# A change to a kernel

A Trainium2 kernel in raw Bass. Each change is traced through the code before it is run; then its result is given, and at the end why.

## The inputs

From the reference program:

~~~python
kernel_name = 'mk_flamingo_gated_d2_seqx_r8_64de3c'
~~~

The reference program's inputs, by name, type and shape:

~~~text
x: float32 [2, 256, 128]
ctx_1024: float32 [2, 512, 128]
g_xattn: float32 [2]
g_ffn: float32 [2]
L0_xattn_Wq: float32 [128, 128]
L0_xattn_bq: float32 [128]
L0_xattn_Wk: float32 [128, 128]
L0_xattn_bk: float32 [128]
L0_xattn_Wv: float32 [128, 128]
L0_xattn_bv: float32 [128]
L0_xattn_Wo: float32 [128, 128]
L0_xattn_bo: float32 [128]
L0_ffn_gate_w: float32 [8, 128]
L0_ffn_ln_w: float32 [128]
L0_ffn_ln_b: float32 [128]
L0_ffn_fc1s: float32 [8, 512, 128]
L0_ffn_b1s: float32 [8, 512]
L0_ffn_fc2s: float32 [8, 128, 512]
L0_ffn_b2s: float32 [8, 128]
L1_xattn_W_Q: float32 [128, 128]
L1_xattn_b_Q: float32 [128]
L1_xattn_W_K: float32 [128, 128]
L1_xattn_b_K: float32 [128]
L1_xattn_W_V: float32 [128, 128]
L1_xattn_b_V: float32 [128]
L1_xattn_W_O: float32 [128, 128]
L1_xattn_b_O: float32 [128]
L1_ffn_router_w: float32 [16, 128]
L1_ffn_gate_up_proj: float32 [16, 128, 256]
L1_ffn_down_proj: float32 [16, 128, 128]
L1_ffn_shared_gate_w: float32 [512, 128]
L1_ffn_shared_up_w: float32 [512, 128]
L1_ffn_shared_down_w: float32 [128, 512]
~~~

## The kernel

This version passes the check below. Parts that the changes do not touch are left out, as marked.

~~~python
from contextlib import ExitStack
import concourse.bass as bass
from concourse import mybir
P = 128
D = 128
NB = 2
SQ = 256
SK = 512
T = NB * SQ
NT = T // P
KC = SK // P
H = 16
DH = D // H
EPS = 1e-5
INV_E = 0.36787944117144233
SCALE = DH ** -0.5
E0 = 8
CAP0 = T // E0
FF0 = 512
FC0 = FF0 // P
PR0 = E0 * CAP0 // P
HE = 2 * E0
HT = T // 2
E1 = 16
F1 = 128
WIN = 128
LAST = T - WIN
PLACES = T + WIN
WIDE = PLACES + WIN
PC1 = T // P
MORE = T // WIN
SF = 512
SFC = SF // P
TERMS = [(i, j) for i in range(3) for j in range(3)]
NROW = len(TERMS) * DH
GH = 4
ZROW = 64
MROW = 96
KROWS = MROW + 2 * GH
HPE = 8
NG = H // GH
UNITS = NB * NG
C_VEC = 0
V_BQ, V_BK, V_BV, V_LNW, V_LNB, V_BQ1, V_BK1, V_BV1 = range(8)
C_B1 = 8
C_GATE = C_B1 + E0 * FC0
C_ROUT = C_GATE + E0
C_END = C_ROUT + E1
K_ID = 0
K_HE = K_ID + P
K_HS = K_HE + H
K_RANK = K_HS + H
K_WSEL = K_RANK + E1
K_TRI = K_WSEL + PR0 * 3 * E0
K_IOTA = K_TRI + P
K_ONE = K_IOTA + CAP0
K_END = K_ONE + P
LN_ORDER = [0, 1, 4, 2, 3]
def ln_done(k, i):
    return LN_ORDER.index(k) * NT + i + 1
ALU = mybir.AluOpType
ACT = mybir.ActivationFunctionType
AX_X = mybir.AxisListType.X
# ... lines 64 to 67 left out
def build(nc, x, small, consts, selq, onerows, gates, rows, ctxT, w0, w1, fc1T, fc2, b2, shGU, shD, gateup, down, kscr, qscr, out):
    with ExitStack() as ctx:
        def sb(name, shape, dt=F32):
            return ctx.enter_context(nc.sbuf_tensor(name, shape, dt))
        def sem(name):
            return ctx.enter_context(nc.semaphore(name))
        bank = ctx.enter_context(nc.psum_tensor("bank", [P, 8, 512], F32))
        kparts = kscr.rearrange("p k s -> (p k) s").rearrange("(j p) s -> j p s", j=3)
        krows = kscr.rearrange("p k s -> (p k) s").rearrange("(j d h) s -> j d h s", j=3, d=DH)
        qrows = nc.dram_tensor("q_rows", (3, DH, H, SQ), BF16).ap()
# ... lines 78 to 90 left out
        gateup_sb = fc2_sb[:].rearrange("p e f d -> p (e f d)").rearrange("p (e k) -> p e k", e=E1)
        ident = const_sb[:, K_ID:K_ID + P]
        def vec(n):
            return small_sb[:, C_VEC + n:C_VEC + n + 1]
        arena = sb("arena", [P, 6 * NT * SK])
        def at(pos, n, pattern, dt=F32, **k):
            v = arena[:, pos:pos + n]
            return (v.bitcast(dt) if dt is not F32 else v).rearrange(pattern, **k)
        def view(n, pattern, **k):
            return at(n * NT * SK, NT * SK, pattern, **k)
# ... lines 101 to 130 left out
        late = kpack[:].rearrange("p h s -> p (h s)").bitcast(F32)
        def late_view(at, n, pattern, dt=F32, **k):
            v = late[:, at:at + n]
            return (v.bitcast(dt) if dt is not F32 else v).rearrange(pattern, **k)
# ... lines 135 to 212 left out
        zT = late_view(1280, WIDE, "p s -> p s")
# ... lines 214 to 222 left out
        L = {n: sem("load_" + n) for n in ("x", "small", "const", "const_b", "gates", "rows", "ctx", "selq", "w0", "ctx_b", "w1", "fc1", "fc2",
                                           "b2", "sh", "gu", "down")}
        S = {n: sem(n) for n in (
# ... lines 226 to 239 left out
        LN_MV = sem("ln_meanvar")
        LN_RS = sem("ln_rstd")
        RES = sem("residual")
        LN_N = sem("ln_normed")
        FIRSTB = [6, 2, 3, 4]
        PACKB = [None, None, 2, 3, 4, 5, 2, 3]
        TAILT, TAILO = 7, (6, 7)
        SHB = [[2, 3, 4, 5], [0, 1, 2, 3]]
        SELB = [(6, 0), (6, 1), (7, 0), (7, 1)]
        SUMB = 4
        FINB = [2, 3, 6, 7]
        LGB = [1, 6]
        SCB = [6, 7, 0, 1]
        TURNB = [4, 5, 6, 7]
        KEPTB = 3
        block = ctx.enter_context(nc.Block())
        @block.sync
        def _(sp):
# ... lines 258 to 261 left out
            sp.dma_start(w1_sb[:], w1).then_inc(L["w1"], 16)
            sp.dma_start(rows_sb[:], rows.to_broadcast([P, 2, D])).then_inc(L["rows"], 16)
            sp.dma_start(selq_bf[:], selq).then_inc(L["selq"], 16)
            for half in range(2):
# ... lines 266 to 291 left out
        def _(pool):
# ... lines 293 to 300 left out
            def ln_rstd(k, i):
                pool.wait_ge(LN_MV, ln_done(k, i + 1))
                pool.tensor_scalar(rstd[:, k, i:i + 2].unsqueeze(2), meanvar[:, k, i:i + 2, 1:2], EPS, None, ALU.add)\
                    .then_inc(S["gchain"], 1)
                gc[0] += 1
                pool.wait_ge(S["gchain"], gc[0])
                pool.tensor_tensor(rstd[:, k, i:i + 2], rstd[:, k, i:i + 2], minus_half[:, i:i + 2], ALU.pow)\
                    .then_inc(LN_RS, 2)
            gc = [0]
            def link(ins):
                gc[0] += 1
                ins.then_inc(S["gchain"], 1)
                pool.wait_ge(S["gchain"], gc[0])
            def residual_bias(l, src):
                pool.wait_ge(S["tanh_done"], 1)
                pool.wait_ge(L["rows"], 16)
                link(pool.tensor_scalar(gbias[:, l, :], rows_sb[:, l, :], tanhg[:, l:l + 1], None, ALU.mult))
                if l:
                    pool.wait_ge(RES, (1 + 1) * NT)
                for i in range(NT):
                    pool.tensor_tensor(xb_sb[:, i, :], src[:, i, :], gbias[:, l, :], ALU.add).then_inc(S["xb"], 1)
# ... lines 322 to 335 left out
            def mean_gone_of(i):
                for k in (i, i + 1):
                    pool.wait_ge(LN_RS, ln_done(4, k))
                    pool.tensor_scalar(mean_gone[:, k:k + 1], meanvar[:, 4, k, 0:1], rstd[:, 4, k:k + 1], -1.0,
                                       ALU.mult, ALU.mult).then_inc(S["mean_gone_set"], 1)
            def keys_half(b):
                return slice(b * SK, (b + 1) * SK)
# ... lines 343 to 398 left out
            pool.iota(iota_places, [[1, T]], base=0, channel_multiplier=0,
                      allow_small_or_imprecise_dtypes=True).then_inc(S["iota_places_set"], 1)
            pool.memset(zT[:, PLACES:WIDE], 0.0).then_inc(S["iota_places_set"], 1)
            pool.wait_ge(S["half_set"], 3)
            def pair(b):
                return slice(2 * b, 2 * b + 2)
            def sigma_power(b):
                pool.wait_ge(S["mx16_sb"], b + 1)
                pool.tensor_tensor(sig[:, 0, pair(b)], inv_e[:, pair(b)], mx16[:, pair(b)], ALU.pow)\
                    .then_inc(S["sig_e"], 1)
            def rest_of(b):
                pool.wait_ge(S["zn_p1"], b + 1)
                pool.tensor_tensor(znr[:, pair(b), :], zn[:, pair(b), :], zn3[:, 0, pair(b), :], ALU.subtract)\
                    .then_inc(S["zn_r1"], 1)
            def last_part(b):
                pool.wait_ge(S["zn_p2"], b + 1)
                pool.wait_ge(S["zn_r1"], b + 1)
                pool.tensor_tensor(zn3[:, 2, pair(b), :], znr[:, pair(b), :], zn3[:, 1, pair(b), :], ALU.subtract)\
                    .then_inc(S["zn_p3"], 1)
# ... lines 418 to 427 left out
        def _(pe):
            def mm(o, lhsT, rhs, start=True, stop=True, **k):
                return pe.matmul(o, lhsT, rhs, start=start, stop=stop, **k)
            def transpose(o, src, n=P):
                return pe.transpose(o, src, ident[0:n, 0:n])
            def keep_running(n, at_bank):
                for _ in range(n):
                    mm(bank[:, at_bank, 0:T], zeros_bf[:], selq_bf[:].rearrange("p k h r -> p (k h r)")[:, 0:T])
            def normed0_turned(i):
                pe.wait_ge(LN_N, 0 * NT + i + 1)
                transpose(bank[:, 4 + i, 0:P], normed[0][:, i, :]).then_inc(S["nT0_ps"], 1)
            def keys0(b):
                mm(bank[:, b, :], w0_sb[:, 1, :], ctxT_sb[:, b * SK:(b + 1) * SK]).then_inc(S["k0_ps"], 1)
            def queries0(i):
                pe.wait_ge(S["nT0_sb"], i + 1)
                if i >= 2:
                    pe.wait_ge(S["q0_sb"], i - 1)
                mm(bank[:, 2 + i % 2, 0:P], w0_sb[:, 0, :], normedT[0][:, i, :]).then_inc(S["q0_ps"], 1)
            def scores0(i):
                pe.wait_ge(S["k0_sb"], i // 2 + 1)
                pe.wait_ge(S["q0_sb"], i + 1)
                mm(bank[:, 4 + i, :], q0T[:, i, :], k0[:, i // 2, :]).then_inc(S["sc0_ps"], 1)
# ... lines 450 to 453 left out
            def values0(b):
                for c in range(b * KC, (b + 1) * KC):
                    mm(bank[:, 2 + b, (c % KC) * P:(c % KC + 1) * P], ctxT_sb[:, c * P:(c + 1) * P],
                       w0_sb[:, 2, :]).then_inc(S["v0_ps"], 1)
# ... lines 458 to 473 left out
            def probs0_turned(i):
                pe.wait_ge(S["probs0_sb"], i + 1)
                if i >= 2:
                    pe.wait_ge(S["va0_sb"], KC * (i - 1))
                for c in range(KC):
                    ins = transpose(bank[:, i, c * P:(c + 1) * P], probs0[:, i, c * P:(c + 1) * P])
                ins.then_inc(S["p0T_ps"], 1)
            def weighted0(i):
                pe.wait_ge(S["p0T_sb"], i + 1)
                pe.wait_ge(S["va0_sb"], KC * (i // 2 + 1))
                for c in range(KC):
                    ins = mm(bank[:, 4 + i, 0:H * (DH + 1)], probs0T[:, i, c * P:(c + 1) * P],
                             va0[:, (i // 2) * KC + c, :, :], start=c == 0, stop=c == KC - 1)
                ins.then_inc(S["pv0_ps"], 1)
            def attention0_turned(i):
                pe.wait_ge(S["att0"], i + 1)
                transpose(bank[:, i, 0:P], att[0][:, i, :, :]).then_inc(S["attT0_ps"], 1)
            def project0(i):
                pe.wait_ge(S["attT0_sb"], i + 1)
                mm(bank[:, 4 + i, 0:D], attT[0][:, i, :], w0_sb[:, 3, :]).then_inc(S["o0_ps"], 1)
# ... lines 494 to 535 left out
            pe.wait_ge(S["edge_sb"], 1)
            transpose(bank[:, 6, 0:HE], edge[:].to_broadcast([HE, P]), HE).then_inc(S["edge_ps"], 1)
            def count_before(pb, mask, n):
                for i in range(NT):
                    o = bank[:, pb, i * n:(i + 1) * n]
                    for k in range(i):
                        mm(o, ones_bf[:], mask[:, k, :], start=k == 0, stop=False)
                    ins = mm(o, tri_bf[:], mask[:, i, :], start=i == 0)
                return ins
# ... lines 545 to 574 left out
            def first_layer(c):
                for u in range(2):
                    e = 2 * c + u
                    ins = mm(bank[u * CAP0:(u + 1) * CAP0, SCB[c], :], yT[:, e * CAP0:(e + 1) * CAP0], fc1T_sb[:, e, :])
                ins.then_inc(S["fc1_ps"], 1)
            def rows0_turned(c):
                if c == 2:
                    pe.wait_ge(S["rows0_act"], 1)
                else:
                    pe.wait_ge(S["rows0_sb"], min(c, 2) + 1)
                for f in range(FC0):
                    ins = transpose(bank[:, TURNB[c], f * P:(f + 1) * P], rows0[:, c, f * P:(f + 1) * P])
                ins.then_inc(S["rows0T_ps"], 1)
            def second_layer(c):
                pe.wait_ge(S["hidg_sb"], c + 1)
                for f in range(FC0):
                    for u in range(2):
                        ins = mm(bank[u * CAP0:(u + 1) * CAP0, 2 + c, 0:D], hidg[:, c, f, u, :],
                                 fc2_sb[:, 2 * c + u, f, :], start=f == 0, stop=f == FC0 - 1)
                ins.then_inc(S["fc2_ps"], 1)
# ... lines 595 to 620 left out
            def normed2_turned(i, at_bank, col):
                pe.wait_ge(LN_N, 2 * NT - 2 + i + 1)
                return transpose(bank[:, at_bank, col:col + P], normed[2][:, i, :])
# ... lines 624 to 633 left out
            def next_ring():
                n = ring[0]
                ring[0] += 1
                before = [k for k in range(n) if RING_BANK[k] == RING_BANK[n]]
                if not before:
                    pass
                elif RING[before[-1]][0] == "max":
                    pe.wait_ge(S["mrow_sb"], RING[before[-1]][1] + 1)
                else:
                    pe.wait_ge(S["ring_free"], READ[before[-1]])
                return RING_BANK[n]
            def pack_part(h, part, at_bank, col):
                pick = selq_bf if h < HPE else selq_up
                return mm(bank[0:NROW, at_bank, col:col + SQ], pick[:, part, h % HPE, :], q3[:, part, 0:SQ],
                          start=part == 0, stop=part == 2)
            def pack_q(pair):
                if PACKB[pair] == 5:
                    pe.wait_ge(S["q1_sb"], NT)
                elif pair - 4 >= 2:
                    pe.wait_ge(S["qpack_sb"], 2 * (pair - 4) + 2)
                else:
                    pe.wait_ge(S["qpack_sb"], FIRSTB.index(PACKB[pair]) + 1)
                for h in (2 * pair, 2 * pair + 1):
                    for part in range(3):
                        ins = pack_part(h, part, PACKB[pair], (h % 2) * SQ)
                ins.then_inc(S["qp_ps"], 2)
            def raw_scores(u, j, qt):
                b, g = divmod(u, NG)
                h = g * GH + j
                r = next_ring()
                mm(bank[:, r, :], qpack[0:NROW, b, h, qt * P:(qt + 1) * P], kpack[0:NROW, h, b * SK:(b + 1) * SK])\
                    .then_inc(S["ring_full"], 1)
            def max_rows(u):
                r = next_ring()
                pe.wait_ge(S["minus_max_set"], u + 1)
                for qt in range(2):
                    ins = mm(bank[MROW:KROWS, r, qt * P:(qt + 1) * P],
                             minus_max[:, u % 2, qt, :, :].rearrange("p k j -> p (k j)"), ident_bf[:])
                ins.then_inc(S["mrow_ps"], 1)
# ... lines 673 to 687 left out
            def weighted(u):
                b, g = divmod(u, NG)
                pe.wait_ge(S["probs1_sb"], (u + 1) * GH)
                if u >= 1:
                    pe.wait_ge(S["outT1_sb"], u)
                else:
                    pe.wait_ge(S["qpack_sb"], 1)
                for kc in range(KC):
                    for j in range(GH):
                        ins = mm(bank[32 * j:32 * j + 32, 6, 0:SQ], va1[:, b * KC + kc, g * GH + j, :],
                                 probs1[:, (u % 2) * GH + j, kc, :], start=kc == 0, stop=kc == KC - 1)
                ins.then_inc(S["pv1_ps"], 1)
            def out_rows(u):
                pe.wait_ge(S["outT1_sb"], u + 1)
                r = next_ring()
                for qt in range(2):
                    ins = transpose(bank[:, r, qt * P:(qt + 1) * P], outT1[:, u % 2, qt * P:(qt + 1) * P])
                ins.then_inc(S["ring_full"], 1)
            def shared_gate_up(f, b, k):
                ins = mm(bank[:, SHB[b][f], k * SQ:(k + 1) * SQ], shGU_sb[:, k, f * P:(f + 1) * P],
                         normedT[3][:, 2 * b:2 * b + 2, :].rearrange("p i t -> p (i t)"))
                if k == 1:
                    ins.then_inc(S["shg_ps"], 1)
            def logits1(i):
                pe.wait_ge(S["nT3_sb"], i + 1)
                mm(bank[:, LGB[i // 2], i * E1:(i + 1) * E1], normedT[3][:, i, :], small_sb[:, C_ROUT:C_ROUT + E1])\
                    .then_inc(S["lg1_ps"], 1)
# ... lines 715 to 721 left out
            for s in range(UNITS + 3):
                for j in range(GH):
# ... lines 724 to 763 left out
                    if (s, j) == FIRST_NORM:
                        for i in range(2):
                            pe.wait_ge(LN_N, 3 * NT - 2 + i + 1)
                            transpose(bank[:, 1, i * P:(i + 1) * P], normed[3][:, i, :]).then_inc(S["nT3_ps"], 1)
            def shared_down(i, *hidden):
                for f in hidden:
                    ins = mm(bank[:, SUMB, i * P:(i + 1) * P], shh[:, f, i * P:(i + 1) * P], shD_sb[:, f, :],
                             start=f == 0, stop=f == SFC - 1)
                return ins
            pe.wait_ge(S["ring_free"], READ[-1])
            for i in (2, 3):
# ... lines 775 to 777 left out
            for i in (2, 3):
                mm(bank[:, TAILO[i - 2], P:2 * P], attT[1][:, i, :], w1_sb[:, 3, :]).then_inc(S["o1_ps"], 1)
            for f in (1, 2, 3):
                for k in range(2):
                    shared_gate_up(f, 0, k)
            pe.wait_ge(S["shh_sb"], 3)
            shared_down(0, 0, 1)
            for i in (2, 3):
                pe.wait_ge(LN_N, 3 * NT - 2 + i + 1)
                transpose(bank[:, TAILT, (i - 2) * P:(i - 1) * P], normed[3][:, i, :]).then_inc(S["nT3_ps"], 1)
            pe.wait_ge(S["shh_sb"], SFC)
            shared_down(0, 2, 3)
            for i in (2, 3):
                logits1(i)
            gate_ps, up_ps, down_ps = (bank[:, b:b + 2, :].rearrange("p b n -> p (b n)") for b in (0, 6, 2))
            def no_window(at_bank):
                for w, n in ((0, T), (1, WIDE - T)):
                    mm(bank[:, at_bank + w, 0:n], zeros_bf[:], selq_bf[:].rearrange("p k h r -> p (k h r)")[:, 0:n])
            def gate_up(e, at):
                for k, o in ((0, gate_ps), (1, up_ps)):
                    ins = mm(o[:, bass.ds(at, WIN)], gateup_sb[:, e, k * F1:(k + 1) * F1], zT[:, bass.ds(at, WIN)])
                return ins
            def project(e, at):
                return mm(down_ps[:, bass.ds(at, WIN)], down_sb[:, e, :], hid1[:, bass.ds(at, WIN)])
            def routed(over):
                def general(one):
                    for e in range(E1):
                        for k in range(MORE):
                            n = e * MORE + k
                            one(e, pe.value_load(general_int[0:1, n:n + 1], min_val=0, max_val=PLACES))
                pe.wait_ge(S["shh_sb"], 2 * SFC)
                pe.wait_ge(S["sel1T_sb"], PC1)
                pe.wait_ge(L["gu"], 32)
                pe.wait_ge(S["zT_sb"], 2)
                gate_up(0, 0)
                pe.wait_ge(S["zT_sb"], 3)
                pe.wait_ge(S["zT_wrapped"], 1)
                pe.wait_ge(S["iota_places_set"], 3)
                for e in range(1, E1 - 1):
                    gate_up(e, first[e])
                if over:
                    pe.wait_ge(S["general_set"], 1)
                    general(gate_up)
                gate_up(E1 - 1, first[E1 - 1]).then_inc(S["gu_ps"], 1)
                shared_down(1, 0, 1, 2, 3)
                no_window(2)
                shared_down(2, 0)
                pe.wait_ge(L["down"], 16)
                pe.wait_ge(S["hid1_sb"], 2)
                for e in range(E1 - 1):
                    project(e, first[e])
                if over:
                    general(project)
                project(E1 - 1, first[E1 - 1]).then_inc(S["down_ps"], 1)
                shared_down(2, 1, 2, 3)
                pe.wait_ge(S["moe1T_sb"], 2)
                for c in range(PC1 + 1):
                    ins = transpose(bank[:, c // 3, (c % 3) * P:(c % 3 + 1) * P], moe1T[:, c * P:(c + 1) * P])
                ins.then_inc(S["moe1_ps"], 1)
                shared_down(3, 0, 1, 2, 3).then_inc(S["shd_ps"], 1)
                pe.wait_ge(S["moe1_sb"], 2)
                for i in range(NT):
                    for c in range(PC1):
                        ins = mm(bank[:, FINB[i], 0:D], sel1T[:, c, i * P:(i + 1) * P], moe1[:, c, :],
                                 start=c == 0, stop=c == PC1 - 1)
                    ins.then_inc(S["final_ps"], 1)
            shared_gate_up(0, 1, 0)
            shared_gate_up(0, 1, 1)
            pe.wait_ge(S["oh_sb"], 1)
            shared_gate_up(1, 1, 0)
            pe.wait_ge(S["oh_sb"], 2)
            for i in range(NT):
                cnt = mm(bank[:, 6, NT * E1:(NT + 1) * E1], ones_bf[:], oh[:, i, :],
                         start=i == 0, stop=i == NT - 1)
            cnt.then_inc(S["count_ps"], 1)
            count_before(7, oh, E1).then_inc(S["cum1_ps"], 1)
            shared_gate_up(1, 1, 1)
            for f in (2, 3):
                pe.wait_ge(S["shh_sb"], f - 1)
                for k in range(2):
                    shared_gate_up(f, 1, k)
            def gathered(at_bank, col, tokens, part):
                for i in range(NT):
                    ins = mm(bank[:, at_bank, col:col + tokens.stop - tokens.start], zn3[:, part, i, :], sel1[:, i, tokens],
                             start=i == 0 and part == 0, stop=i == NT - 1 and part == 2)
                return ins
            pe.wait_ge(S["shh_sb"], 3)
            for i in range(NT):
                pe.wait_ge(S["sel1_sb"], i + 1)
                for c, (at_bank, half) in enumerate(SELB):
                    o = half * T + i * P
                    ins = pe.transpose(bank[:, at_bank, :].bitcast(BF16)[:, o:o + P], sel1[:, i, c * P:(c + 1) * P], ident_bf[:])
            ins.then_inc(S["sel1T_ps"], 1)
            pe.wait_ge(S["shh_sb"], SFC)
            pe.wait_ge(S["zn_p1"], 2)
            gathered(5, 0, slice(0, T), 0)
            pe.wait_ge(S["zn_p2"], 2)
            gathered(5, 0, slice(0, T), 1)
            pe.wait_ge(S["zn_p3"], 2)
            gathered(5, 0, slice(0, T), 2).then_inc(S["zT_ps"], 1)
            pe.wait_ge(S["starts_set"], 1)
            _, (large, *first) = nc.values_load_multi_w_load_instructions(
                starts_int[0:1, :], engines=[mybir.EngineType.PE], min_val=0, max_val=PLACES,
                skip_runtime_bounds_check_because="counts of at most T tokens, and starts of at most T moved by at most WIN")
            with pe.If(large <= WIN):
                routed(False)
            with pe.Else():
                routed(True)
        @block.scalar
        def _(act):
            act.dma_start(const_sb[:, 0:K_RANK], consts[:, 0:K_RANK]).then_inc(L["const"], 16)
            act.dma_start(w0_sb[:], w0).then_inc(L["w0"], 16)
            act.wait_ge(S["half_set"], 1)
            act.activation(sig[:, 0, :], minus_half[:], ACT.Tanh)
            def copies(ps, sbs, dst, src):
                for i in range(NT):
                    act.wait_ge(S[ps], i + 1)
                    act.copy(dst(i), src(i)).then_inc(S[sbs], 1)
            copies("nT0_ps", "nT0_sb", lambda i: normedT[0][:, i, :], lambda i: bank[:, 4 + i, 0:P])
# ... lines 897 to 920 left out
            def centred(i):
                act.wait_ge(LN_MV, ln_done(1, i))
                act.activation(minus_centred[:, i, :], res[0][:, i, :], ACT.Identity, scale=-1.0, bias=meanvar[:, 1, i, 0:1])\
                    .then_inc(S["turned_sign"], 1)
            def centred_turned(i):
                act.wait_ge(S["nT1_ps"], i + 1)
                act.copy(normedT[1][:, i, :], bank[:, 2 + i, 0:P]).then_inc(S["nT1_sb"], 1)
# ... lines 928 to 957 left out
            def expert_rows(i):
                act.wait_ge(S["mean_gone_set"], i + 1)
                act.activation(yn[:, i, :], normed[1][:, i, :], ACT.Identity, scale=rstd[:, 4, i:i + 1],
                               bias=mean_gone[:, i:i + 1]).then_inc(S["yn_sb"], 1)
            def keys_second(b):
                act.wait_ge(S["k1_rest"], b + 1)
                act.copy(k3[:, 1, b * SK:(b + 1) * SK], k1r[:, b * SK:(b + 1) * SK]).then_inc(S["k1_mid"], 1)
# ... lines 965 to 972 left out
            def values_copied(c):
                act.wait_ge(S["va1_zero"], 2)
                act.wait_ge(S["v1_ps"], KC * (c // KC + 1))
                act.copy(va1[:, c, :, 0:DH], bank[:, 2 + c // KC, (c % KC) * P:(c % KC + 1) * P]
                         .rearrange("p (h d) -> p h d", d=DH)).then_inc(S["va1_sb"], 1)
# ... lines 978 to 993 left out
            for half in range(2):
                act.wait_ge(S["fc2_ps"], 2 * (half + 1))
                act.dma_start(gateup_sb[:, half * E0:(half + 1) * E0, :], gateup[:, half * E0:(half + 1) * E0, :])\
                    .then_inc(L["gu"], 16)
            for i in range(2):
# ... lines 999 to 1001 left out
            def pack_head(h):
                act.wait_ge(S["qp_ps"], h + 1)
                act.copy(qpack[0:NROW, 0, h, :], bank[0:NROW, FIRSTB[h], 0:SQ]).then_inc(S["qpack_sb"], 1)
            def pack(pair):
                act.wait_ge(S["qp_ps"], 2 * pair + 2)
                act.copy(qpack[0:NROW, 0, 2 * pair:2 * pair + 2, :],
                         bank[0:NROW, PACKB[pair], :].rearrange("p (h t) -> p h t", h=2)).then_inc(S["qpack_sb"], 2)
# ... lines 1009 to 1013 left out
            for s in range(UNITS + 3):
                for j in range(GH):
# ... lines 1016 to 1029 left out
                    if j == MAX_SLOT and 0 <= s - 1 < UNITS:
# ... lines 1031 to 1034 left out
                        act.copy(qpack[MROW:KROWS, b, g * GH:(g + 1) * GH, :],
                                 bank[MROW:KROWS, r, 0:SQ].unsqueeze(1).to_broadcast([2 * GH, GH, SQ]))\
                            .then_inc(S["mrow_sb"], 1)
                    if (s, j) == (0, 1):
# ... lines 1039 to 1051 left out
            def shared_gate(f, b):
                act.wait_ge(S["shg_ps"], b * SFC + f + 1)
                act.activation(sgate[:, f, b * SQ:(b + 1) * SQ], bank[:, SHB[b][f], 0:SQ], ACT.Silu).then_inc(S["shg_sb"], 1)
            def sel1_copied(c):
                at_bank, half = SELB[c]
                act.copy(sel1T[:, c, :], bank[:, at_bank, :].bitcast(BF16)[:, half * T:(half + 1) * T])\
                    .then_inc(S["sel1T_sb"], 1)
            def first_part(b):
                act.wait_ge(S["sigma_sb"], b + 1)
                for i in (2 * b, 2 * b + 1):
                    act.activation(zn[:, i, :], normed[3][:, i, :], ACT.Identity, scale=sig[:, 2, i:i + 1])\
                        .then_inc(S["zn_sb"], 1)
                act.wait_ge(S["zn_sb"], 2 * b + 2)
                act.copy(zn3[:, 0, 2 * b:2 * b + 2, :], zn[:, 2 * b:2 * b + 2, :]).then_inc(S["zn_p1"], 1)
            def second_part(b):
                act.wait_ge(S["zn_r1"], b + 1)
                act.copy(zn3[:, 1, 2 * b:2 * b + 2, :], znr[:, 2 * b:2 * b + 2, :]).then_inc(S["zn_p2"], 1)
            act.wait_ge(S["attT1_ps"], NT)
            act.activation(attT[1][:, 2:4, :].rearrange("p i t -> p (i t)"), bank[:, TAILT, 0:SQ], ACT.Identity,
                           bias=vec(V_BV1)).then_inc(S["attT1_sb"], 2)
            first_part(0)
            shared_gate(0, 0)
            shared_gate(1, 0)
            second_part(0)
            shared_gate(2, 0)
            shared_gate(3, 0)
            act.wait_ge(S["nT3_ps"], NT)
            act.copy(normedT[3][:, 2:4, :].rearrange("p i t -> p (i t)"), bank[:, TAILT, 0:SQ]).then_inc(S["nT3_sb"], 2)
            shared_gate(0, 1)
            first_part(1)
            shared_gate(1, 1)
            shared_gate(2, 1)
            shared_gate(3, 1)
            second_part(1)
            act.wait_ge(S["sel1T_ps"], 1)
            for c in range(len(SELB)):
                sel1_copied(c)
            act.wait_ge(S["zT_sb"], 1)
            act.copy(zT[:, T:PLACES], zT[:, LAST:T]).then_inc(S["zT_wrapped"], 1)
            act.wait_ge(S["gu_ps"], 1)
            for places in (slice(0, WIDE // 2), slice(WIDE // 2, WIDE)):
                act.activation(gate1[:, places], bank[:, 0:2, :].rearrange("p b n -> p (b n)")[:, places], ACT.Silu)\
                    .then_inc(S["gate1_sb"], 1)
            act.wait_ge(S["down_ps"], 1)
            act.copy(moe1T[:, 0:T], bank[:, 2, :]).then_inc(S["moe1T_sb"], 1)
            act.wait_ge(S["moe1_ps"], 1)
            act.copy(moe1[:, 0:3, :].rearrange("p c d -> p (c d)"), bank[:, 0, 0:3 * P]).then_inc(S["moe1_sb"], 1)
        @block.vector
        def _(dve):
            chain = [0]
            def link(ins):
                chain[0] += 1
                ins.then_inc(S["vchain"], 1)
                dve.wait_ge(S["vchain"], chain[0])
            def ln_stats(k, i, src):
                link(dve.bn_stats(stats[:, k, i, :], src))
                dve.bn_aggr(meanvar[:, k, i, :], stats[:, k, i, :]).then_inc(LN_MV, 1)
            def ln_apply(k, i):
                dve.wait_ge(LN_RS, ln_done(k, i))
                dve.tensor_scalar(normed[k][:, i, :], ln_in[k][:, i, :], meanvar[:, k, i, 0:1], rstd[:, k, i:i + 1],
                                  ALU.subtract, ALU.mult).then_inc(LN_N, 1)
# ... lines 1113 to 1120 left out
            dve.tensor_copy(va0[:, :, :, DH:DH + 1],
                            hs.unsqueeze(1).unsqueeze(3).to_broadcast([P, NB * KC, H, 1]))
            dve.wait_ge(L["small"], 16)
            for b in range(NB):
                dve.wait_ge(S["k0_ps"], b + 1)
                dve.scalar_tensor_tensor(
                    out=k0[:, b, :].rearrange("p (j h) -> p j h", h=H),
                    in0=bank[:, b, :].rearrange("p (j h) -> p j h", h=H), scalar=vec(V_BK),
                    in1=he.unsqueeze(1).to_broadcast([P, SK // H, H]), op0=ALU.add, op1=ALU.mult)\
                    .then_inc(S["k0_sb"], 1)
            def masked_v(b):
                dve.wait_ge(S["v0_ps"], (b + 1) * KC)
                for c in range(b * KC, (b + 1) * KC):
                    dve.tensor_tensor(va0[:, c, :, 0:DH],
                                      bank[:, 2 + b, (c % KC) * P:(c % KC + 1) * P].rearrange("p (h d) -> p h d", d=DH),
                                      hs.unsqueeze(2).to_broadcast([P, H, DH]), ALU.mult).then_inc(S["va0_sb"], 1)
            for i in range(NT):
                dve.wait_ge(S["sc0_ps"], i + 1)
                s_v = bank[:, 4 + i, :].rearrange("p (j h) -> p j h", h=H)
                link(dve.tensor_reduce(mx0[:, i, :], bank[:, 4 + i, :].rearrange("p (j h) -> p h j", h=H), AX_X, ALU.max))
                dve.tensor_tensor(shifted[:, i, :].rearrange("p (j h) -> p j h", h=H), s_v,
                                  mx0[:, i, :].unsqueeze(1).to_broadcast([P, SK // H, H]), ALU.subtract)\
                    .then_inc(S["shift0"], 1)
                if i >= 2:
                    masked_v(i - 2)
            for i in range(NT):
                dve.wait_ge(S["pv0_ps"], i + 1)
                pv = bank[:, 4 + i, 0:H * (DH + 1)].rearrange("p (h d) -> p h d", d=DH + 1)
                link(dve.reciprocal(rden0[:, i, :].unsqueeze(2), pv[:, :, DH:DH + 1]))
                dve.tensor_tensor(att[0][:, i, :, :], pv[:, :, 0:DH],
                                  rden0[:, i, :].unsqueeze(2).to_broadcast([P, H, DH]), ALU.mult).then_inc(S["att0"], 1)
            for i in range(NT):
                dve.wait_ge(S["o0_ps"], i + 1)
# ... lines 1154 to 1158 left out
            def stats_again(i):
                dve.wait_ge(LN_N, 1 * NT + i + 1)
                ln_stats(4, i, normed[1][:, i, :])
            def stats_of_normed(i):
                dve.wait_ge(S["rstd_sign"], i)
                link(dve.bn_stats(stats[:, 4, i, :], normed[1][:, i, :]))
            def aggregate_normed(i):
                dve.bn_aggr(meanvar[:, 4, i, :], stats[:, 4, i, :]).then_inc(LN_MV, 1)
# ... lines 1167 to 1173 left out
            link(dve.scalar_tensor_tensor(out=ex[:], in0=lg, scalar=-1.0,
                                          in1=rstd[:, 1, :].unsqueeze(2).to_broadcast([P, NT, E0]), op0=ALU.mult, op1=ALU.mult))
            link(dve.tensor_reduce(mxe[:], ex[:], AX_X, ALU.max))
            dve.tensor_tensor(ex[:], ex[:], mxe[:].unsqueeze(2).to_broadcast([P, NT, E0]), ALU.subtract).then_inc(S["sh0"], 1)
            stats_of_normed(2)
            dve.wait_ge(S["ex0"], 1)
            link(dve.tensor_reduce(sme[:], ex[:], AX_X, ALU.add))
            link(dve.reciprocal(sme[:], sme[:]))
            dve.tensor_tensor(score[:].rearrange("p (a h) e -> p h a e", h=2), ex[:].rearrange("p (h a) e -> p h a e", h=2),
                              sme[:].rearrange("p (h a) -> p h a", h=2).unsqueeze(3).to_broadcast([P, 2, NT // 2, E0]),
                              ALU.mult).then_inc(S["score_sb"], 1)
            aggregate_normed(2)
# ... lines 1186 to 1200 left out
            score_now = score[:].rearrange("p (i h) e -> p h i e", h=2)
            edge_now = bank[:, 6, 0:E0].unsqueeze(1).unsqueeze(1).to_broadcast([P, 2, NT // 2, E0])
            for m, test in ((0, ALU.is_gt), (1, ALU.is_equal)):
                ins = dve.tensor_tensor(marks[:, :, m, :].rearrange("p (h i) e -> p h i e", h=2), score_now, edge_now, test)
# ... lines 1205 to 1212 left out
            for i in range(NT):
                dve.tensor_tensor(sel0[:, i, :, :], iota_bf[:].unsqueeze(1).to_broadcast([P, E0, CAP0]),
                                  slot0[:, i, :].unsqueeze(2).to_broadcast([P, E0, CAP0]), ALU.is_equal)\
                    .then_inc(S["sel0_sb"], 1)
            dve.wait_ge(S["yT_ps"], 1)
            dve.tensor_scalar(yT[:], bank[:, 4, :], vec(V_LNW), vec(V_LNB), ALU.mult, ALU.add).then_inc(S["yT_sb"], 1)
            def rows0_copied(c):
                dve.wait_ge(S["fc1_ps"], c + 1)
                dve.tensor_copy(rows0[:, c, :], bank[:, SCB[c], :]).then_inc(S["rows0_sb"], 1)
            def hidden_bias(c):
                dve.wait_ge(S["rows0T_ps"], c + 1)
                dve.tensor_tensor(
                    hid[:, c, :, :, :], bank[:, TURNB[c], :].rearrange("p (f u s) -> p f u s", f=FC0, u=2),
                    small_sb[:, C_B1 + 2 * FC0 * c:C_B1 + 2 * FC0 * (c + 1)].rearrange("p (u f) -> p f u", u=2)
                    .unsqueeze(3).to_broadcast([P, FC0, 2, CAP0]), ALU.add).then_inc(S["hid_sb"], 1)
            dve.wait_ge(S["k3_sb"], NB)
            rows0_copied(0)
# ... lines 1230 to 1246 left out
            for i in range(NT):
# ... lines 1248 to 1253 left out
                if i == 2:
                    ln_apply(2, 0)
                    ln_apply(2, 1)
            t = slice(0, SQ)
            q_ps = bank[:, SCB[0]:SCB[0] + 2, 0:P]
            by_tile = lambda q: q.rearrange("p (i t) -> p i t", i=2)
# ... lines 1260 to 1270 left out
            def residual3(i):
                dve.wait_ge(S["o1_ps"], max(i + 1, 2))
                dve.wait_ge(S["xb"], NT + i + 1)
                o = bank[:, 1, (2 + i) * P:(3 + i) * P] if i < 2 else bank[:, TAILO[i - 2], P:2 * P]
                dve.scalar_tensor_tensor(out=res[2][:, i, :], in0=o, scalar=tanhg[:, 1:2],
                                         in1=xb_sb[:, i, :], op0=ALU.mult, op1=ALU.add).then_inc(RES, 1)
                dve.wait_ge(RES, 2 * NT + i + 1)
                ln_stats(3, i, res[2][:, i, :])
            lg1 = bank[:, :, 0:NT * E1].rearrange("p b (i e) -> p b i e", e=E1)
            rank = const_sb[:, K_RANK:K_RANK + E1].unsqueeze(1).to_broadcast([P, 2, E1])
            def best_expert(b):
                dve.wait_ge(S["lg1_ps"], 2 * b + 2)
                dve.tensor_reduce(mx16[:, 2 * b:2 * b + 2], lg1[:, LGB[b], 2 * b:2 * b + 2, :], AX_X, ALU.max)\
                    .then_inc(S["mx16_sb"], 1)
            high_at = {}
            def unit_max(u):
                b, g = divmod(u, NG)
                return mx1[:, b * 2:b * 2 + 2, g * GH:(g + 1) * GH]
            def max_high(u):
                dve.wait_ge(S["ring_free"], MAXED[u])
                if u >= 2:
                    dve.wait_ge(S["mrow_ps"], u - 1)
                dve.tensor_scalar(minus_max[:, u % 2, :, 0, :], unit_max(u), -1.0, None, ALU.mult).then_inc(S["vchain"], 1)
                chain[0] += 1
                high_at[u] = chain[0]
            def max_low(u):
                dve.wait_ge(S["vchain"], high_at[u])
                dve.scalar_tensor_tensor(out=minus_max[:, u % 2, :, 1, :], in0=unit_max(u), scalar=-1.0,
                                         in1=minus_max[:, u % 2, :, 0, :], op0=ALU.mult, op1=ALU.subtract)\
                    .then_inc(S["minus_max_set"], 1)
            for n, item in enumerate(RING):
                if item[0] == "max":
                    continue
# ... lines 1304 to 1317 left out
                else:
# ... lines 1319 to 1321 left out
                    rd = rden1[:, b * 2:b * 2 + 2, g * GH:(g + 1) * GH]
                    link(dve.reciprocal(rd.unsqueeze(3), o[:, :, :, DH:DH + 1]))
                    dve.tensor_tensor(att[1][:, b * 2:b * 2 + 2, g * GH:(g + 1) * GH, :], o[:, :, :, 0:DH],
                                      rd.unsqueeze(3).to_broadcast([P, 2, GH, DH]), ALU.mult)\
                        .then_inc(S["ring_free"], 1)
                    if u == NG:
# ... lines 1328 to 1332 left out
            def shared_hidden(f, b):
                dve.wait_ge(S["shg_sb"], b * SFC + f + 1)
                dve.tensor_tensor(shh[:, f, b * SQ:(b + 1) * SQ], bank[:, SHB[b][f], SQ:2 * SQ],
                                  sgate[:, f, b * SQ:(b + 1) * SQ], ALU.mult).then_inc(S["shh_sb"], 1)
            def one_hot(b):
                i = slice(2 * b, 2 * b + 2)
                dve.wait_ge(S["mx16_sb"], b + 1)
                link(dve.tensor_tensor(eq16[:, i, :], lg1[:, LGB[b], i, :], mx16[:, i].unsqueeze(2).to_broadcast([P, 2, E1]),
                                       ALU.is_equal))
                link(dve.tensor_tensor(eq16[:, i, :], eq16[:, i, :], rank, ALU.mult))
                link(dve.tensor_reduce(kmax[:, i], eq16[:, i, :], AX_X, ALU.max))
                dve.tensor_tensor(oh[:, i, :], eq16[:, i, :], kmax[:, i].unsqueeze(2).to_broadcast([P, 2, E1]), ALU.is_equal)\
                    .then_inc(S["oh_sb"], 1)
            def sigma(b):
                i = slice(2 * b, 2 * b + 2)
                dve.wait_ge(S["sig_e"], b + 1)
                link(dve.tensor_scalar(sig[:, 1, i], sig[:, 0, i], 1.0, None, ALU.add))
                dve.reciprocal(sig[:, 2, i], sig[:, 1, i]).then_inc(S["sigma_sb"], 1)
# ... lines 1351 to 1365 left out
            link(dve.tensor_tensor(start[:], upto[:], count[:], ALU.subtract))
            dve.wait_ge(S["cum1_ps"], 1)
            link(dve.tensor_tensor(placed[:], bank[:, 7, 0:NT * E1].rearrange("p (i e) -> p i e", e=E1),
                                   start[:].unsqueeze(1).to_broadcast([P, NT, E1]), ALU.add))
            link(dve.tensor_tensor(placed[:], placed[:], oh[:], ALU.mult))
            link(dve.tensor_reduce(place[:], placed[:], AX_X, ALU.add))
            dve.wait_ge(S["iota_places_set"], 2)
            for i in range(NT):
                dve.tensor_scalar(sel1[:, i, :], iota_places, place[:, i:i + 1], None, ALU.is_equal)\
                    .then_inc(S["sel1_sb"], 1)
            link(dve.tensor_scalar(start_moved[:], start[:], float(LAST), float(WIN), ALU.is_gt, ALU.mult))
            link(dve.tensor_tensor(window[:], start[:], start_moved[:], ALU.add))
            link(dve.tensor_reduce(most[:], count[0:1, :], AX_X, ALU.max))
            link(dve.tensor_copy(starts_int[:, 0:1], most[:]))
            dve.tensor_copy(starts_int[:, 1:1 + E1], window[0:1, :]).then_inc(S["starts_set"], 1)
            for f in range(SFC):
                shared_hidden(f, 1)
            dve.wait_ge(S["zT_ps"], 1)
            for places in (slice(LAST, T), slice(0, WIN), slice(WIN, LAST)):
                dve.tensor_copy(zT[:, places], bank[:, 5, places]).then_inc(S["zT_sb"], 1)
            link(dve.tensor_scalar(start_moved[:], start[:], float(LAST), float(2 * T), ALU.is_le, ALU.mult))
            link(dve.tensor_tensor(start_moved[:], start_moved[:], start[:], ALU.add))
            link(dve.tensor_reduce(first_moved[:], start_moved[:], AX_X, ALU.min))
            link(dve.tensor_tensor(moved[:], last_places[:], first_moved[:], ALU.is_ge))
            link(dve.tensor_tensor(kept_place[:], last_places[:], first_moved[:], ALU.is_lt))
            link(dve.tensor_tensor(last_start[:], window[:], count[:], ALU.add))
            link(dve.tensor_scalar(last_start[:], last_start[:], float(-WIN), None, ALU.add))
            for k in range(MORE):
                link(dve.scalar_tensor_tensor(out=clipped[:], in0=window[0:1, :], scalar=float(k * WIN),
                                              in1=last_start[0:1, :], op0=ALU.add, op1=ALU.min))
                set_k = dve.tensor_tensor(general_int[0:1, k:E1 * MORE:MORE], clipped[:], window[0:1, :], ALU.max)
                if k == MORE - 1:
                    set_k.then_inc(S["general_set"], 1)
                else:
                    link(set_k)
            for k, places in enumerate((slice(0, WIDE // 2), slice(WIDE // 2, WIDE))):
                dve.wait_ge(S["gate1_sb"], k + 1)
                dve.tensor_tensor(hid1[:, places], bank[:, 6:8, :].rearrange("p b n -> p (b n)")[:, places],
                                  gate1[:, places], ALU.mult).then_inc(S["hid1_sb"], 1)
            dve.wait_ge(S["down_ps"], 1)
            dve.tensor_copy(moe1T[:, T:PLACES], bank[:, 3, 0:PLACES - T]).then_inc(S["moe1T_sb"], 1)
            dve.wait_ge(S["moe1_ps"], 1)
            link(dve.tensor_scalar(tail1, bank[:, 1, P:2 * P], moved[:], None, ALU.mult))
            dve.scalar_tensor_tensor(out=moe1[:, 3, :], in0=bank[:, 1, 0:P], scalar=kept_place[:], in1=tail1,
                                     op0=ALU.mult, op1=ALU.add).then_inc(S["moe1_sb"], 1)
            dve.wait_ge(S["shd_ps"], 1)
            for i in range(NT):
                dve.scalar_tensor_tensor(out=xs[:, i, :], in0=bank[:, SUMB, i * P:(i + 1) * P], scalar=tanhg[:, 3:4],
                                         in1=res[2][:, i, :], op0=ALU.mult, op1=ALU.add).then_inc(S["xs_sb"], 1)
            for i in range(NT):
                dve.wait_ge(S["final_ps"], i + 1)
                dve.wait_ge(S["xs_sb"], i + 1)
                dve.scalar_tensor_tensor(out=res[3][:, i, :], in0=bank[:, FINB[i], 0:D], scalar=tanhg[:, 3:4],
                                         in1=xs[:, i, :], op0=ALU.mult, op1=ALU.add).then_inc(S["res3"], 1)
SCORE_LAG = 2 * GH - 1
VALUE_SLOT, MAX_SLOT, OUT_SLOT = 1, 1, 3
def ring_items():
    items = []
    for s in range(UNITS + 3):
        for j in range(GH):
            if s < UNITS:
                items += [("score", s, j, 0), ("score", s, j, 1)]
            if j == MAX_SLOT and 0 <= s - 1 < UNITS:
                items.append(("max", s - 1))
            if j == OUT_SLOT and 0 <= s - 3 < UNITS:
                items.append(("out", s - 3))
    return items
RING = ring_items()
RING_BANK = [(7, 0, 1)[n % 3] for n in range(len(RING))]
LAST_SCORE = RING.index(("score", UNITS - 1, GH - 1, 1))
SPARE_FROM = max(n for n in range(LAST_SCORE + 1) if RING_BANK[n] == 1)
RING_BANK[LAST_SCORE + 1:] = [(7, 0)[n % 2] for n in range(len(RING) - LAST_SCORE - 1)]
FIRST_ATT, FIRST_OUT, FIRST_NORM = (UNITS, 1), (UNITS, 3), (UNITS + 1, 3)
READ = [sum(it[0] != "max" for it in RING[:n + 1]) for n in range(len(RING))]
MAXED = [READ[RING.index(("score", u, GH - 1, 1))] for u in range(UNITS)]
OUT_ITEM = [READ[RING.index(("out", u))] for u in range(UNITS)]
def kernel(**a):
# ... lines 1443 to 1459 left out
    consts = np.concatenate(
        [np.eye(P, dtype=f32), (p[:, None] // DH == heads).astype(f32), (p[:, None] % H == heads).astype(f32),
         np.tile(np.arange(E1, 0, -1, dtype=f32), (P, 1)), wsel.reshape(P, -1),
         (p[:, None] < p[None, :]).astype(f32), np.tile(np.arange(1, CAP0 + 1, dtype=f32), (P, 1)),
         np.ones((P, P), f32)], axis=1)
    selq = np.zeros((P, 3, HPE, NROW), mybir.dt.np(BF16))
    for n, (i, j) in enumerate(TERMS):
        for h in range(HPE):
            for d in range(DH):
                selq[h * DH + d, i, h, n * DH + d] = 1
    b2 = np.repeat(a["L0_ffn_b2s"].reshape(PR0, 2, D).transpose(1, 0, 2), CAP0, axis=0)
    arrays = {
        "x": tiles, "small": small, "consts": consts, "selq": selq, "onerows": np.ones((2, H, NB * SK), mybir.dt.np(BF16)),
        "gates": np.tile(np.concatenate([a["g_xattn"], a["g_ffn"]]), (P, 1)),
# ... lines 1474 to 1480 left out
        "shGU": np.stack([a["L1_ffn_shared_gate_w"].T, a["L1_ffn_shared_up_w"].T], axis=1),
        "shD": a["L1_ffn_shared_down_w"].T.reshape(SFC, P, D).transpose(1, 0, 2),
        "gateup": a["L1_ffn_gate_up_proj"].transpose(1, 0, 2),
        "down": a["L1_ffn_down_proj"].transpose(1, 0, 2),
# ... lines 1485 to 1487 left out
    for name, v in arrays.items():
        feed[f"in_{name}"] = np.ascontiguousarray(v)
        aps[name] = nc.dram_tensor(f"in_{name}", v.shape, mybir.dt.from_np(v.dtype), kind="ExternalInput").ap()
    kscr = nc.dram_tensor("k_parts", (P, 3, NB * SK), BF16).ap()
    qscr = nc.dram_tensor("q_parts", ((H - HPE) * DH, 3, T), BF16).ap()
    out = nc.dram_tensor("out", (P, NT, D), F32, kind="ExternalOutput").ap()
    build(nc, **aps, kscr=kscr, qscr=qscr, out=out)
    r = run(nc, [feed], core_ids=[0])
    got = r.results[0]["out"]
    return np.ascontiguousarray(np.asarray(got).transpose(1, 0, 2)).reshape(NB, SQ, D)
~~~

## The check

Each version is built for the chip and then run in the instruction-level simulator with its race detector on. The run must end, and the outputs must be finite and agree with the reference within bounds. A version can fail by a data race, a semaphore race, a deadlock, NaN or inf, wrong values, a read of memory that it has not written, or a refusal by the build. The simulator fills memory that was never written with NaN and refuses most reads of bytes that still belong to an earlier tile.

## Change 1, to the kernel above

~~~diff
--- before.py
+++ after.py
@@ -793,10 +793,10 @@
             def no_window(at_bank):
                 for w, n in ((0, T), (1, WIDE - T)):
                     mm(bank[:, at_bank + w, 0:n], zeros_bf[:], selq_bf[:].rearrange("p k h r -> p (k h r)")[:, 0:n])
-            def gate_up(e, at):
-                for k, o in ((0, gate_ps), (1, up_ps)):
-                    ins = mm(o[:, bass.ds(at, WIN)], gateup_sb[:, e, k * F1:(k + 1) * F1], zT[:, bass.ds(at, WIN)])
-                return ins
+            def gate(e, at):
+                return mm(gate_ps[:, bass.ds(at, WIN)], gateup_sb[:, e, 0:F1], zT[:, bass.ds(at, WIN)])
+            def up(e, at):
+                return mm(up_ps[:, bass.ds(at, WIN)], gateup_sb[:, e, F1:2 * F1], zT[:, bass.ds(at, WIN)])
             def project(e, at):
                 return mm(down_ps[:, bass.ds(at, WIN)], down_sb[:, e, :], hid1[:, bass.ds(at, WIN)])
             def routed(over):
@@ -805,23 +805,25 @@
                         for k in range(MORE):
                             n = e * MORE + k
                             one(e, pe.value_load(general_int[0:1, n:n + 1], min_val=0, max_val=PLACES))
-                pe.wait_ge(S["shh_sb"], 2 * SFC)
                 pe.wait_ge(S["sel1T_sb"], PC1)
                 pe.wait_ge(L["gu"], 32)
-                pe.wait_ge(S["zT_sb"], 2)
-                gate_up(0, 0)
-                pe.wait_ge(S["zT_sb"], 3)
+                pe.wait_ge(S["zT_sb"], 1)
+                gate(0, 0)
                 pe.wait_ge(S["zT_wrapped"], 1)
                 pe.wait_ge(S["iota_places_set"], 3)
                 for e in range(1, E1 - 1):
-                    gate_up(e, first[e])
+                    gate(e, first[e])
                 if over:
                     pe.wait_ge(S["general_set"], 1)
-                    general(gate_up)
-                gate_up(E1 - 1, first[E1 - 1]).then_inc(S["gu_ps"], 1)
+                    general(gate)
+                gate(E1 - 1, first[E1 - 1]).then_inc(S["gu_ps"], 1)
+                up(0, 0)
+                for e in range(1, E1 - 1):
+                    up(e, first[e])
+                if over:
+                    general(up)
+                up(E1 - 1, first[E1 - 1]).then_inc(S["gu_ps"], 1)
                 shared_down(1, 0, 1, 2, 3)
-                no_window(2)
-                shared_down(2, 0)
                 pe.wait_ge(L["down"], 16)
                 pe.wait_ge(S["hid1_sb"], 2)
                 for e in range(E1 - 1):
@@ -829,11 +831,12 @@
                 if over:
                     general(project)
                 project(E1 - 1, first[E1 - 1]).then_inc(S["down_ps"], 1)
-                shared_down(2, 1, 2, 3)
+                shared_down(2, 0, 1, 2)
                 pe.wait_ge(S["moe1T_sb"], 2)
                 for c in range(PC1 + 1):
                     ins = transpose(bank[:, c // 3, (c % 3) * P:(c % 3 + 1) * P], moe1T[:, c * P:(c + 1) * P])
                 ins.then_inc(S["moe1_ps"], 1)
+                shared_down(2, 3)
                 shared_down(3, 0, 1, 2, 3).then_inc(S["shd_ps"], 1)
                 pe.wait_ge(S["moe1_sb"], 2)
                 for i in range(NT):
@@ -875,6 +878,8 @@
             gathered(5, 0, slice(0, T), 1)
             pe.wait_ge(S["zn_p3"], 2)
             gathered(5, 0, slice(0, T), 2).then_inc(S["zT_ps"], 1)
+            pe.wait_ge(S["shh_sb"], 2 * SFC)
+            no_window(2)
             pe.wait_ge(S["starts_set"], 1)
             _, (large, *first) = nc.values_load_multi_w_load_instructions(
                 starts_int[0:1, :], engines=[mybir.EngineType.PE], min_val=0, max_val=PLACES,
@@ -1086,10 +1091,11 @@
             act.wait_ge(S["sel1T_ps"], 1)
             for c in range(len(SELB)):
                 sel1_copied(c)
-            act.wait_ge(S["zT_sb"], 1)
-            act.copy(zT[:, T:PLACES], zT[:, LAST:T]).then_inc(S["zT_wrapped"], 1)
+            act.wait_ge(S["zT_ps"], 1)
+            act.copy(zT[:, LAST:PLACES].rearrange("p (r s) -> p r s", r=2),
+                     bank[:, 5, LAST:T].unsqueeze(1).to_broadcast([P, 2, WIN])).then_inc(S["zT_wrapped"], 1)
             act.wait_ge(S["gu_ps"], 1)
-            for places in (slice(0, WIDE // 2), slice(WIDE // 2, WIDE)):
+            for places in (slice(0, PLACES // 2), slice(PLACES // 2, PLACES)):
                 act.activation(gate1[:, places], bank[:, 0:2, :].rearrange("p b n -> p (b n)")[:, places], ACT.Silu)\
                     .then_inc(S["gate1_sb"], 1)
             act.wait_ge(S["down_ps"], 1)
@@ -1381,8 +1387,7 @@
             for f in range(SFC):
                 shared_hidden(f, 1)
             dve.wait_ge(S["zT_ps"], 1)
-            for places in (slice(LAST, T), slice(0, WIN), slice(WIN, LAST)):
-                dve.tensor_copy(zT[:, places], bank[:, 5, places]).then_inc(S["zT_sb"], 1)
+            dve.tensor_copy(zT[:, 0:LAST], bank[:, 5, 0:LAST]).then_inc(S["zT_sb"], 1)
             link(dve.tensor_scalar(start_moved[:], start[:], float(LAST), float(2 * T), ALU.is_le, ALU.mult))
             link(dve.tensor_tensor(start_moved[:], start_moved[:], start[:], ALU.add))
             link(dve.tensor_reduce(first_moved[:], start_moved[:], AX_X, ALU.min))
@@ -1398,7 +1403,8 @@
                     set_k.then_inc(S["general_set"], 1)
                 else:
                     link(set_k)
-            for k, places in enumerate((slice(0, WIDE // 2), slice(WIDE // 2, WIDE))):
+            dve.wait_ge(S["gu_ps"], 2)
+            for k, places in enumerate((slice(0, PLACES // 2), slice(PLACES // 2, PLACES))):
                 dve.wait_ge(S["gate1_sb"], k + 1)
                 dve.tensor_tensor(hid1[:, places], bank[:, 6:8, :].rearrange("p b n -> p (b n)")[:, places],
                                   gate1[:, places], ALU.mult).then_inc(S["hid1_sb"], 1)
~~~

### Trace

1. Hunks in order.
   - `gate_up` splits into `gate` (banks 0-1) and `up` (banks 6-7).
   - `routed` loses its waits on `shh_sb` 8 and on `zT_sb` 2 and 3. It waits on `zT_sb` 1, issues all gates, then all ups, with `gu_ps` incremented once after each. `no_window(2)` and the early `shared_down(2, 0)` leave it.
   - `shared_down(2, ...)` becomes f = 0, 1, 2 before the `moe1T` transposes and f = 3 after them (bank 4).
   - Before the `If`, a wait on `shh_sb` 8 and `no_window(2)` (banks 2-3) are added.
   - ACT copies bank 5 columns 384:512 twice into `zT[:, 384:640]`, after `zT_ps`. The `gate1` halves shrink from 384 to 320 columns.
   - DVE copies only bank 5 columns 0:384, with one `zT_sb` increment.
   - DVE waits on `gu_ps` 2 and writes `hid1` over 640 columns instead of 768.

2. Split of `gate_up`. The constants are LAST = 384, PLACES = 640, WIDE = 768, WIN = 128. A start of at most 384 gives a window ending at or before 512. A start of 385 or more is moved by 128, so it begins at 513 or later. No window crosses a bank: a first trip at 0 covers bank 0 columns 0:128, and a last possible one at 640 covers bank 1 columns 128:256. Operands are the same slices as before, with F1 = 128 columns each.

3. Are banks 0, 1, 6 and 7 free for them? `shared_hidden(f, 1)` reads `SHB[1]` = 0, 1, 2, 3. Its eighth increment is now awaited by `pe.wait_ge(S["shh_sb"], 2 * SFC)` ahead of the `If`, so it precedes every gate. Banks 6 and 7 hold the `sel1` transposes, and `pe.wait_ge(S["sel1T_sb"], PC1)` needs all four ACT copies. Both are closed by those waits.

4. Can the earlier `shh_sb` wait deadlock? PE issues `zT_ps` first, then waits. DVE reaches `shared_hidden(f, 1)` after setting `starts_set`. Those need `shg_sb` 5 to 8 from ACT, which needs `shg_ps` increments that PE issued before the `sel1` transposes. `sel1_sb` comes from DVE after `cum1_ps`, also earlier on PE. No wait in this chain looks forward to `no_window(2)`.

5. Semaphore values. `gu_ps` goes 0, 1, 2, both from PE matmuls, and the Trainium skill (TensorE page) says matmuls complete in program order. ACT waits 1 and reads banks 0-1 while PE writes 6-7; these are different banks. DVE waits 2 before reading 6-7. `zT_sb` has one increment and its single wait asks for 1.

6. Bank 4 sums. `shared_down(2, 0, 1, 2)` starts at f = 0, and f = 3 follows with start false. Between them stand transposes into banks 0 and 1 (c // 3 is 0, 0, 0, 1, 1), so no start touches bank 4 in the gap. `shared_down(3, ...)` begins only after f = 3. The accumulation holds.

7. `no_window(2)` clears banks 2 and 3 columns 0:512 and 0:256 after `shh_sb` 8, the last read of those banks by `shared_hidden`. The projections follow on PE. The order is intact.

8. `zT` before its first reader. DVE writes 0:384, ACT writes 384:512 and 512:640, and Pool writes 640:768. Gate 0 reads 0:128 after `zT_sb` 1; the others wait on `zT_wrapped` 1 and `iota_places_set` 3. The values equal the old ones: both repeats carry bank 5 columns 384:512. The shape [P, 2, 128] matches the broadcast source, and ACT may read PSUM and write SBUF.

9. Does anything order the two reads of bank 5? DVE has `dve.wait_ge(S["zT_ps"], 1)` and then `dve.tensor_copy(zT[:, 0:LAST], bank[:, 5, 0:LAST])`. ACT has `act.wait_ge(S["zT_ps"], 1)` and then its copy from `bank[:, 5, LAST:T]`. Both are released by the same PE increment. ACT's removed line `act.wait_ge(S["zT_sb"], 1)` had ordered it after a DVE copy, and its old source was SBUF. After the change ACT waits on nothing from DVE that follows the DVE copy, and DVE waits on no ACT event between `shg_sb` 8 and its copy.
   - ACT's preceding work is `second_part(1)` and four `sel1_copied` calls. DVE's is `shared_hidden(3, 1)`. Either may arrive late, but no semaphore separates the reads, and 384 columns on DVE can easily overlap 256 elements on ACT.
   - The columns are disjoint, but both reads cover all 128 partitions of one bank. The Trainium skill (PSUM page) states that ScalarE and VectorE on the same bank and quadrant collide even when both only read, disjoint columns included, and that colliding reads return wrong data. This is a real unordered bank conflict.

10. Narrowing of `hid1`. DVE writes columns 0:640 in two trips, 0:320 and 320:640. `project` reads `hid1[:, bass.ds(at, WIN)]`. With a start of 400, `at` is 528 and columns 528:656 are read, including 640:656. An empty last expert with start 512 reads 640:768 whole. The old loop wrote up to 768; no printed line now writes 640:768 under this name.
    - Do these values reach the output? They land in `down_ps` columns 640 and above. `moe1T` takes bank 2 whole and bank 3 columns 0:128, thus only 0:640. Each matmul output column depends only on its own moving column, so correct data is not altered.
    - Are the bytes written by an earlier alias? The definition of `hid1` is left out, so this is not guessed at. If they were never written, the projection is a read of memory that it has not written, which the check can refuse; if they were, and do not still belong to an earlier tile, the result is likely only discarded garbage.

11. Narrowing of `gate1` to 640 matches the `hid1` loop: half k of `gate1` is awaited through `gate1_sb` k + 1 with the same slices. The slice 320:640 spans banks 0-1, as 384:768 did not; ACT and DVE reading a flat two-bank view was already done with 0:384 inside one bank and 384:768 across the boundary, so the view form itself is legal.

12. The `over` branch calls `general` three times instead of two, after `general_set`. `general_int` has no later writer. Whether 64 further register loads fit is not settled by printed lines.

13. Weighing. Two places stand: the unordered ACT and DVE reads of bank 5, met as soon as `zT_ps` rises, and the later `hid1` columns 640:768 that lost their writer. The first is fully visible and earlier; its exposure depends on both copies overlapping or on the detector counting read against read. The second depends on hidden aliasing. The forecast is a PSUM bank conflict on bank 5, with an unwritten read of `hid1` as the next likely failure.

Verdict before the run: it fails with a data race (chance of passing: 36 in 100).

### Result

The version failed with a data race.

~~~text
PsumBankConflict: PSUM bank conflict (core 0): Activation READ(bank) and the earlier DVE READ(bank) both use PSUM bank 5, partitions 0-31, and nothing orders them: the earlier instruction is DVE instruction #278 and engine Activation is only synchronized with DVE instructions through #268.
Prior Instruction I-7423 : DVE TensorCopy wait:S[zT_ps]>=1 out=[dt.float32@kpack_set+1280:[[8192, 128], [1, 384]]] in=[dt.float32@bank_set+2560:[[4096, 128], [1, 384]]]  update:S[zT_sb]++1
Current Instruction I-6844 : ACT TensorCopy wait:S[zT_ps]>=1 out=[dt.float32@kpack_set+1664:[[8192, 128], [1, 256]]] in=[dt.float32@bank_set+2944:[[4096, 128], [0, 2], [1, 128]]]  update:S[zT_wrapped]++1
~~~

## Trying a fix

Step 9 found this fault: on bank 5, DVE #278 reads columns 0:384 and the ACT copy reads 384:512, while Activation is synchronized with DVE only through #268. Waiting on `zT_sb` supplies the missing edge, because the DVE copy already increments it.

~~~diff
--- before.py
+++ after.py
@@ -1092,5 +1092,5 @@
             for c in range(len(SELB)):
                 sel1_copied(c)
-            act.wait_ge(S["zT_ps"], 1)
+            act.wait_ge(S["zT_sb"], 1)
             act.copy(zT[:, LAST:PLACES].rearrange("p (r s) -> p r s", r=2),
                      bank[:, 5, LAST:T].unsqueeze(1).to_broadcast([P, 2, WIN])).then_inc(S["zT_wrapped"], 1)
~~~

ACT now reads bank 5 only after the DVE copy completes, and that copy in turn follows `zT_ps`, so the PE result is covered too. DVE needs only earlier ACT increments before it, so no cycle forms. The remaining risk is `hid1` columns 640:768, which the narrowed loop no longer writes and `project` may read. They likely alias bytes written earlier, and their results are discarded. Chance of passing: 77 in 100.

The patched version passed the check.

The pass confirms that waiting on `zT_sb` orders the two reads of bank 5; the patched version was not run on a chip. The patch cures the fault and keeps ACT's PSUM source, giving up only the overlap of the two copies. The reverse order, DVE waiting on `zT_wrapped`, would also separate them. The forecast's aliasing of `hid1` is a guess at left-out lines; the pass shows only that the check accepts the narrowed loops.

## Why change 1 failed

The deciding rule is on the PSUM page of the Trainium skill: ScalarE and VectorE on one bank and quadrant collide even when both only read and the columns are disjoint. Before change 1 ACT copied `zT[:, LAST:T]` from SBUF, so of the two only DVE read bank 5 there. On a chip, any run where the reads overlap would raise `PSUM_COLLISION` and could read wrong values (not run).

The trace in hindsight. Step 9 decided it.

Step 11 is false: "The slice 320:640 spans banks 0-1, as 384:768 did not". The boundary is at 512, so 384:768 covered bank 0 columns 384:512 and bank 1 columns 0:256; the same step later says so.

Step 13 ranked an "unwritten read of `hid1`" as the next likely failure. The patched version keeps the 640-column loops, so `hid1` columns 640:768 have no writer under this name in any printed line there either, and it passed; the check does not object. Step 10 left the aliasing of `hid1` open because its definition is left out, and the pass does not settle it. Step 12's doubt about 64 further loads is settled for the build: the three `general` calls remain.

To carry over. When a change moves one engine's source from an SBUF copy to the PSUM bank that another engine is still reading, check for a semaphore between the two reads, since disjoint columns and read-only access do not keep ACT and DVE apart in one bank and quadrant.
